# A change to a kernel

A Trainium2 kernel in raw Bass. Each change is traced through the code before it is run; then its result is given, and at the end why.

## The kernel

This version passes the check below. Parts that the changes do not touch are left out, as marked.

~~~python
from contextlib import ExitStack
import concourse.bass as bass
from concourse import mybir
P = 128
F32 = mybir.dt.float32
ALU = mybir.AluOpType
ACT = mybir.ActivationFunctionType
AX = mybir.AxisListType
EPS = 1e-5
def mamba_layer(nc, x, in_proj_w, conv_w, conv_b, x_proj_w, dt_proj_w, dt_proj_b, A_log, D, out_proj_w,
                ln_g, ln_b, bc_scratch, x_all, x_mid):
    B, L, DM = x.shape
# ... lines 13 to 15 left out
    T = B * L
    BLOCKS = T // P
    C = 512
    CHUNKS = T // C
    SEQ_CHUNKS = L // C
    CB = C // P
    HALVES = DIN // P
# ... lines 23 to 32 left out
    with ExitStack() as ctx:
        def sb(name, shape):
            return ctx.enter_context(nc.sbuf_tensor(name, shape, F32))
        def bank(name):
            return ctx.enter_context(nc.psum_tensor(name, [P, C], F32))
        def sem(name):
            return ctx.enter_context(nc.semaphore(name))
# ... lines 40 to 69 left out
        relu = sb("relu", [P, HALVES, C])
# ... lines 71 to 83 left out
        base = sb("base", [P, CB, P])
# ... lines 85 to 160 left out
        def _(sp):
            x_v = x.rearrange("b (n p) d -> p (b n) d", p=P)
            for i in range(BLOCKS // 8):
                sp.dma_start(x_all[:, 8 * i:8 * i + 8, :], x_v[:, 8 * i:8 * i + 8, :]).then_inc(x_in[i], 16)
            sp.wait_ge(zeroed, 1)
            sp.dma_start(w_xproj[:, :, 0:2 * N], x_proj_w[:, R:].rearrange("(h p) n -> p h n", p=P)).then_inc(weights_in, 16)
            sp.dma_start(w_xproj[:, :, 2 * N:2 * N + R], x_proj_w[:, 0:R].rearrange("(h p) n -> p h n", p=P)).then_inc(weights_in, 16)
            sp.dma_start(w_dt[2 * N:2 * N + R, :], dt_proj_w).then_inc(weights_in, 16)
            def bc_replicate(n):
                sp.wait_ge(bc_ready, n + 1)
                if not isinstance(n, int) or n >= 1:
                    sp.wait_ge(bcrep_landed, 64 * n)
                sp.dma_start(bc_scratch, bc[0:2 * N, :]).then_inc(scr_written, 16)
                sp.wait_ge(scr_written, 16 * n + 16)
                if not isinstance(n, int) or n >= 2:
                    sp.wait_ge(consts_ready, 1)
                    sp.wait_ge(mul_done, K * n - K)
                    sp.wait_ge(hc_done, K * n - K)
                src = bc_scratch.rearrange("(j s) t -> s j t", s=S)
                for st in range(S):
                    dst = bc_rep[DG * st:DG * st + DG, at(n % 2, 1), :, :].rearrange("p o j t -> p (o j) t")
                    sp.dma_start(dst, src[st:st + 1, :, :].broadcast_to([DG, 2 * J, C])).then_inc(bcrep_landed, 16)
            def delta_replicate(n, half):
                sp.wait_ge(consts_ready, 1)
                if half == 0:
                    sp.wait_ge(delta_ready, n + 1)
                if not isinstance(n, int) or n >= 1:
                    sp.wait_ge(exp_done, K * n - K + (K // HALVES) * (half + 1))
# ... lines 189 to 195 left out
            def body(f, first, second, finish):
                if second:
                    sp.wait_ge(consts_ready, 1)
# ... lines 199 to 202 left out
            sp.wait_ge(x1_done, CHUNKS)
            if x_mid is not None:
                sp.dma_start(x_mid.rearrange("b (n p) d -> p (b n) d", p=P), x_all[:, :, :]).then_inc(mid_out, 16)
                sp.wait_ge(mid_out, 16)
        @block.gpsimd
        def _(pool):
# ... lines 209 to 226 left out
            for st in range(S):
                g.affine_select(out=gather[:, :], in_=gather[:, :], compare_op=ALU.not_equal, fill=1.0, base=-DG * st,
                                pattern=[[-1, DG]], channel_multiplier=1).then_inc(gather_step, 1)
# ... lines 230 to 242 left out
            def softplus_sum(n):
# ... lines 244 to 246 left out
                g.tensor_tensor(flat, ln[:, :, :], flat, ALU.subtract).then_inc(d1_done, 1)
                pool.wait_ge(d1_done, n + 1)
                g.tensor_tensor(flat, flat, e[:, :, :], ALU.add).then_inc(d2_done, 1)
                pool.wait_ge(d2_done, n + 1)
                g.tensor_tensor(flat, flat, relu[:, :, :], ALU.add).then_inc(delta_ready, 1)
            softplus_sum(0)
            def body(f, first, second, finish):
                for gr in range(G):
# ... lines 255 to 264 left out
                    for j in range(J):
                        hk = h[:, at0 + j, :]
                        c_rep = bc_rep[:, at(f % 2, 1), J + j, :].rearrange("p o t -> p (o t)")
                        g.tensor_tensor(hk, hk, c_rep, ALU.mult).then_inc(hc_done, 1)
            walk(pool, body)
        @block.vector
        def _(dve):
            v = nc.vector
            def normalise(n):
                if not isinstance(n, int) or n >= 1:
                    dve.wait_ge(tr_done, n)
                for b in range(CB):
                    m = mv[:, at(n * CB + b, 1), 0]
                    sc = scale_n[:, at(n * CB + b, 1)]
                    last = v.tensor_scalar(xh[:, b, :], x_all[:, at(n * CB + b, 1), :].rearrange("p o d -> p (o d)"),
                                           m, sc, ALU.subtract, ALU.mult)
                last.then_inc(xh_ready, 1)
            def statistics(part, lo, hi):
# ... lines 283 to 292 left out
                v.tensor_scalar(var_eps[:, lo:hi], mv[:, lo:hi, 1], EPS, None, ALU.add).then_inc(vareps_ready, 1)
                dve.wait_ge(rstd_ready, part + 1)
                v.tensor_tensor(scale_n[:, lo:hi], mv[:, lo:hi, 1], rstd[:, lo:hi], ALU.mult).then_inc(ts_done, 1)
                dve.wait_ge(ts_done, 2 * part + 1)
                v.tensor_tensor(var2[:, lo:hi], scale_n[:, lo:hi], rstd[:, lo:hi], ALU.mult).then_inc(ts_done, 1)
                dve.wait_ge(ts_done, 2 * part + 2)
                v.tensor_scalar(var2[:, lo:hi], var2[:, lo:hi], EPS, None, ALU.add).then_inc(var2_ready, 1)
# ... lines 300 to 303 left out
                v.tensor_tensor(scale_n[:, lo:hi], rstd[:, lo:hi], rstd2[:, lo:hi], ALU.mult).then_inc(norm_ready, 1)
# ... lines 305 to 308 left out
            v.tensor_scalar(conv_b_half[:, :], conv_b_half[:, :], 0.5, None, ALU.mult).then_inc(halfbias_ready, 1)
            dve.wait_ge(aneg_ready, 1)
            v.tensor_scalar(a_neg[:, :, :], a_neg[:, :, :], -1.0, None, ALU.mult).then_inc(aneg_ready, 1)
# ... lines 312 to 319 left out
            def silu_u(n):
                dve.wait_ge(uact_done, 2 * n + 2)
                v.scalar_tensor_tensor(out=chunk_copy(u, n), in0=chunk_copy(zg, n), scalar=1.0, in1=chunk_copy(u, n),
                                       op0=ALU.add, op1=ALU.mult).then_inc(u_ready, 1)
            def silu_z(n):
                for half in range(HALVES):
                    z = zg[:, at(n % UZ, 1), half, :].rearrange("p o t -> p (o t)")
                    dve.wait_ge(zact_done, 2 * n + half + 1)
                    v.scalar_tensor_tensor(out=z, in0=z, scalar=1.0, in1=pa[half][:, :],
                                           op0=ALU.add, op1=ALU.mult).then_inc(zg_done, 1)
            def log1p_grid(n):
# ... lines 331 to 335 left out
                v.tensor_scalar(delta[:, :, :], e[:, :, :], 1.0, 1.0, ALU.add, ALU.subtract).then_inc(g_ready, 1)
            def delta_u(n):
                dve.wait_ge(delta_ready, n + 1)
                v.tensor_tensor(w[:, at(n % 2, 1), :, :].rearrange("p o h t -> p (o h) t"), delta[:, :, :],
                                u[:, at(n % UZ, 1), :, :].rearrange("p o h t -> p (o h) t"), ALU.mult).then_inc(w_ready, 1)
            def gate(f, half):
# ... lines 342 to 344 left out
                v.scalar_tensor_tensor(out=yg[:, half, :], in0=u[:, at(f % UZ, 1), half, :].rearrange("p o t -> p (o t)"),
                                       scalar=d_skip[:, half:half + 1], in1=y_ps[half][:, :],
                                       op0=ALU.mult, op1=ALU.add).then_inc(yv_done, 1)
                dve.wait_ge(yv_done, 2 * f + half + 1)
                v.scalar_tensor_tensor(out=yg[:, half, :], in0=yg[:, half, :], scalar=0.5,
                                       in1=zg[:, at(f % UZ, 1), half, :].rearrange("p o t -> p (o t)"),
                                       op0=ALU.mult, op1=ALU.mult).then_inc(yg_done, 1)
            def residual(f):
                dve.wait_ge(op_done, f + 1)
                dve.wait_ge(base_ready, f + 1)
                v.tensor_tensor(x_all[:, at(f * CB, CB), :], pa[1][:, :].rearrange("p (b d) -> p b d", b=CB),
                                base[:, :, :], ALU.add).then_inc(x1_done, 1)
            def mul(f, k):
# ... lines 358 to 364 left out
                v.tensor_tensor(dbu[k % 2][:, :], w_ps[gr % 2][:, :],
                                bc_rep[:, at(f % 2, 1), j, :].rearrange("p o t -> p (o t)"),
                                ALU.mult).then_inc(mul_done, 1)
            def scan(f, k):
# ... lines 369 to 375 left out
                v.tensor_tensor_scan(h[:, k % H_RING, :], da[:, k % DA_RING, :], dbu[k % 2][:, :],
                                     carry[:, at(slot(f), 1), k], ALU.mult, ALU.add).then_inc(scan_done, 1)
# ... lines 378 to 411 left out
        def _(act):
            a = nc.scalar
            act.dma_start(win[:, :], in_proj_w).then_inc(weights_in, 16)
            act.dma_start(delta[:, :, :].rearrange("p h t -> p (h t)"),
                          conv_w.rearrange("(o d) k -> o (d k)", o=1).broadcast_to([P, DIN * TAPS])).then_inc(weights_in, 16)
# ... lines 417 to 427 left out
            def norm_out(n):
                act.wait_ge(tr_done, n + 1)
                a.activation(xn_t[:, xn_cols(n, PAD)], pa[0][:, :], ACT.Identity, scale=g_col[:, :],
                             bias=b_col[:, :]).then_inc(xn_ready, 1)
            def tanh_u(n, half):
# ... lines 433 to 439 left out
                a.activation(th, pa[1 - half][:, :], ACT.Tanh, scale=0.5,
                             bias=conv_b_half[:, half:half + 1]).then_inc(uact_done, 1)
            def tanh_z(n, half):
# ... lines 443 to 445 left out
                a.activation(zg[:, at(n % UZ, 1), half, :].rearrange("p o t -> p (o t)"), pa[half][:, :],
                             ACT.Tanh, scale=0.5).then_inc(zact_done, 1)
            def bc_out(n):
# ... lines 449 to 452 left out
                a.activation(bc[:, :], pa[1][:, :], ACT.Identity).then_inc(bc_ready, 1)
            def softplus_parts(n):
                for half in range(HALVES):
# ... lines 456 to 459 left out
                    a.activation(relu[:, half, :], pa[1 - half][:, :], ACT.Relu,
                                 bias=dt_bias[:, half:half + 1]).then_inc(dact_done, 1)
                act.wait_ge(dact_done, 2 * n + 2)
                a.activation(e[:, :, :], ln[:, :, :], ACT.Exp, scale=-1.0).then_inc(e_ready, 1)
                act.wait_ge(e_ready, n + 1)
                a.activation(ln[:, :, :], e[:, :, :], ACT.Ln, bias=1.0).then_inc(ln_ready, 1)
            def base_out(f):
                if not isinstance(f, int) or f >= 1:
                    act.wait_ge(x1_done, f)
                for b in range(CB):
                    i = f * CB + b
                    last = a.activation(base[:, b, :], x_all[:, at(i, 1), :].rearrange("p o d -> p (o d)"), ACT.Identity,
                                        scale=scale_b[:, at(i, 1)], bias=shift_b[:, at(i, 1)])
                last.then_inc(base_ready, 1)
            def exp_tile(f, k):
# ... lines 475 to 479 left out
                a.activation(da[:, k % DA_RING, :], delta_rep[:, gr, :], ACT.Exp,
                             scale=a_rep[:, gr, j:j + 1]).then_inc(exp_done, 1)
# ... lines 482 to 515 left out
        def _(pe):
            t = nc.tensor
            def transpose_x(n):
                pe.wait_ge(xh_ready, n + 1)
                if not isinstance(n, int) or n >= 1:
# ... lines 521 to 524 left out
            def project_u(n, half):
                pe.wait_ge(xn_ready, n + 1)
                if not isinstance(n, int) or n >= 1:
# ... lines 528 to 532 left out
            def project_z(n):
                pe.wait_ge(uact_done, 2 * n + 2)
                for half in range(HALVES):
                    if half == 1 and (not isinstance(n, int) or n >= 3):
# ... lines 537 to 554 left out
            def spread_w(f, gr):
# ... lines 556 to 558 left out
                if not isinstance(f, int) or f >= 1 or gr >= 2:
# ... lines 560 to 562 left out
            def sum_states(f, pair):
                half = pair // 2
                pe.wait_ge(hc_done, K * f + 8 * pair + 8)
                if pair % 2 == 0 and (not isinstance(f, int) or f >= 1):
# ... lines 567 to 598 left out
            def body(f, first, second, finish):
                for gr in range(G):
# ... lines 601 to 609 left out
                    if finish and gr == 1:
# ... lines 611 to 615 left out
                    if finish and gr == 4:
# ... lines 617 to 624 left out
                        sum_states(f, (gr - 3) // 2)
                    if first and gr == 6:
                        project_z(f + 2)
            walk(pe, body)
# ... lines 629 to 647 stand in the diff
            return ctx.enter_context(nc.sbuf_tensor(name, shape, dt))
        def sem(name):
            return ctx.enter_context(nc.semaphore(name))
        w1_in = sb("w1_in", [P, E, FC, D])
        w2_in = sb("w2_in", [P, E, F])
# ... lines 653 to 672 stand in the diff
        f_var2 = sb("f_var2", [P, BLOCKS])
        f_half = sb("f_half", [P, BLOCKS])
        f_rstd = sb("f_rstd", [P, BLOCKS])
        f_rstd2 = sb("f_rstd2", [P, BLOCKS])
        feats = sb("feats", [P, BLOCKS, D])
# ... lines 678 to 683 left out
        neg_exp = sb("neg_exp", [P, BLOCKS])
        block_count = sb("block_count", [P, E, BLOCKS])
        upto = sb("upto", [P, E, BLOCKS])
        more = sb("more", [P, E, BLOCKS])
        tiles = sb("tiles", [P, E])
        tiles_upto = sb("tiles_upto", [P, E])
        start = sb("start", [P, E])
# ... lines 691 to 715 stand in the diff
        smallt_ready = sem("f_smallt_ready")
        wtr_done = sem("f_wtr_done")
        wev_done = sem("f_wev_done")
        fst_done = sem("f_fst_done")
# ... lines 720 to 725 left out
        fscale_done = sem("f_fscale_done")
        fsn_done = sem("f_fsn_done")
        feats_ready = sem("f_feats_ready")
        ftr_done = sem("f_ftr_done")
        ftev_done = sem("f_ftev_done")
        score_done = sem("f_score_done")
# ... lines 732 to 801 stand in the diff
                            pattern=[[1, P]], channel_multiplier=-1).then_inc(consts_done, 1)
            pool.wait_ge(fvar_done, 1)
# ... lines 804 to 826 stand in the diff
            for i in range(BLOCKS):
                last = v.bn_stats(f_stats[:, i, :], x_ext[:, i, 0:D])
            last.then_inc(fst_done, 1)
            dve.wait_ge(fst_done, 1)
# ... lines 831 to 834 left out
            v.tensor_scalar(f_var[:, :], f_mv[:, :, 1], EPS, None, ALU.add).then_inc(fvar_done, 1)
            v.tensor_copy(x_ext[:, :, MEAN], f_mv[:, :, 0])
            dve.wait_ge(frstd_done, 1)
            v.tensor_tensor(f_var2[:, :], f_mv[:, :, 1], f_rstd[:, :], ALU.mult).then_inc(fv1, 1)
            dve.wait_ge(fv1, 1)
            v.tensor_tensor(f_var2[:, :], f_var2[:, :], f_rstd[:, :], ALU.mult).then_inc(fv1, 1)
            dve.wait_ge(fv1, 2)
            v.tensor_scalar(f_var2[:, :], f_var2[:, :], EPS, None, ALU.add).then_inc(fvar2_done, 1)
            v.tensor_scalar(x_ext[:, :, SCALE_B], f_rstd[:, :], 1.0, None, ALU.add).then_inc(fscale_done, 1)
            v.scalar_tensor_tensor(out=x_ext[:, :, SHIFT_B], in0=f_mv[:, :, 0], scalar=-1.0, in1=f_rstd[:, :],
                                   op0=ALU.mult, op1=ALU.mult).then_inc(fscale_done, 1)
            for i in range(BLOCKS):
                last = v.tensor_scalar(feats[:, i, :], x_ext[:, i, 0:D], f_mv[:, i, 0:1], f_rstd[:, i:i + 1],
                                       ALU.subtract, ALU.mult)
                if i % CB == CB - 1:
# ... lines 850 to 858 stand in the diff
                steps[0] += 1
                ins.then_inc(route, 1)
                dve.wait_ge(route, steps[0])
            def over_blocks(ap):
                return ap.unsqueeze(1).broadcast_to([P, BLOCKS, E])
            def over_experts(ap, n):
                return ap.unsqueeze(2).broadcast_to([P, n, E])
            dve.wait_ge(score_done, CHUNKS)
            dve.wait_ge(route, 1)
            then(v.tensor_copy(score[:, :, :].rearrange("p b e -> p (b e)"), bk[6][:, 0:BLOCKS * E]))
            then(v.tensor_reduce(best[:, :], score[:, :, :], AX.X, ALU.max))
            then(v.tensor_tensor(less[:, :, :], score[:, :, :], over_experts(best[:, :], BLOCKS), ALU.is_lt))
            then(v.scalar_tensor_tensor(out=less[:, :, :], in0=less[:, :, :], scalar=float(E), in1=over_blocks(e_of[:, :]),
                                        op0=ALU.mult, op1=ALU.add))
            then(v.tensor_reduce(first[:, :], less[:, :, :], AX.X, ALU.min))
            v.tensor_tensor(onehot[:, :, :], over_blocks(e_of[:, :]), over_experts(first[:, :], BLOCKS),
                            ALU.is_equal).then_inc(onehot_ready, 1)
            dve.wait_ge(prefix_done, 2)
            then(v.tensor_copy(block_count[:, :, :], bk[5][:, 0:BLOCKS * E].rearrange("p (b e) -> p e b", e=E)))
            for e in range(E):
                last = v.tensor_tensor_scan(upto[:, e, :], ones[:, 0:BLOCKS], block_count[:, e, :], 0.0, ALU.mult, ALU.add)
            then(last)
            then(v.tensor_tensor(more[:, :, :], upto[:, :, BLOCKS - 1:BLOCKS].broadcast_to([P, E, BLOCKS]),
                                 rows_of[:, :].unsqueeze(1).broadcast_to([P, E, BLOCKS]), ALU.is_gt))
            then(v.tensor_reduce(tiles[:, :], more[:, :, :], AX.X, ALU.add))
            then(v.tensor_tensor_scan(tiles_upto[:, :], ones[:, 0:E], tiles[:, :], 0.0, ALU.mult, ALU.add))
            then(v.tensor_tensor(start[:, :], tiles_upto[:, :], tiles[:, :], ALU.subtract))
            then(v.tensor_scalar(start[:, :], start[:, :], float(P), None, ALU.mult))
            then(v.tensor_tensor(offset[:, :, :], upto[:, :, :], block_count[:, :, :], ALU.subtract))
            then(v.tensor_tensor(offset[:, :, :], offset[:, :, :], start[:, :].unsqueeze(2).broadcast_to([P, E, BLOCKS]), ALU.add))
            then(v.tensor_tensor(place[:, :, :], bk[4][:, 0:BLOCKS * E].rearrange("p (b e) -> p b e", e=E),
# ... lines 890 to 943 stand in the diff
            for i, src in enumerate((centroids, gamma, beta)):
                act.dma_start(small_in[:, i, :], src).then_inc(small_landed, 16)
            act.wait_ge(smallt_mm, 1)
            a.activation(small_t[:, :, :].rearrange("p i e -> p (i e)"), bk[7][:, 0:3 * E], ACT.Identity)\
             .then_inc(smallt_ready, 1)
            act.wait_ge(smallt_ready, 1)
            for n in range(2 * E):
                e = n // 2
                act.wait_ge(wtr_done, n + 1)
                if n % 2 == 0:
                    a.activation(w1_raw[:, e, :], bk[0][:, :], ACT.Identity)
# ... lines 955 to 960 stand in the diff
                    act.wait_ge(score_done, c - 1)
# ... lines 962 to 988 stand in the diff
        def _(pe):
            t = nc.tensor
            pe.wait_ge(consts_done, 1)
            pe.wait_ge(small_landed, 48)
# ... lines 993 to 998 stand in the diff
                    pe.wait_ge(wev_done, n - 1)
                if n == 0:
                    pe.wait_ge(w1_landed, 16)
                    pe.wait_ge(w2_landed, 16)
                for c in range(FC):
                    src = w1_in[:, e, c, :] if n % 2 == 0 else w2_in[:, e, P * c:P * c + P]
                    last = t.transpose(bk[n % 2][:, P * c:P * c + P], src, f_ident[:, :])
                last.then_inc(wtr_done, 1)
            def score_blocks(c):
                pe.wait_ge(ftev_done, c + 1)
                if c == 0:
                    pe.wait_ge(smallt_ready, 1)
                for b in range(CB):
                    i = CB * c + b
                    last = t.matmul(bk[6][:, E * i:E * i + E], feats_t[:, c % 2, P * b:P * b + P], small_t[:, 0, :],
                                    start=True, stop=True)
                last.then_inc(score_done, 1)
            for c in range(CHUNKS):
# ... lines 1017 to 1019 left out
                for b in range(CB):
                    last = t.transpose(bk[4 + c % 2][:, P * b:P * b + P], feats[:, CB * c + b, :], f_ident[:, :])
                last.then_inc(ftr_done, 1)
                if c:
                    score_blocks(c - 1)
            score_blocks(CHUNKS - 1)
            pe.wait_ge(onehot_ready, 1)
            flat = onehot[:, :, :].rearrange("p b e -> p (b e)")
            t.matmul(bk[4][:, 0:BLOCKS * E], before[:, :], flat, start=True, stop=True).then_inc(prefix_done, 1)
# ... lines 1029 to 1089 stand in the diff
def kernel(**inputs):
    import numpy as _np
    import concourse.bacc as _bacc
    from concourse.bass_utils import run_bass_kernel_spmd as _run
    nc = _bacc.Bacc("TRN2", target_bir_lowering=False, num_devices=1)
    arrays = {}
    def declare(name):
        a = _np.ascontiguousarray(inputs[name])
        arrays["in_" + name] = a
        return nc.dram_tensor("in_" + name, a.shape, F32, kind="ExternalInput").ap()
    mamba_inputs = [declare("L0_attn_" + n) for n in _MAMBA]
    ffn_inputs = [declare("L0_ffn_" + n) for n in _FFN]
    shape = inputs["L0_attn_x"].shape
    out = nc.dram_tensor("out", (shape[0] * shape[1], shape[2]), F32, kind="ExternalOutput").ap()
    program(nc, mamba_inputs, ffn_inputs, out)
    r = _run(nc, [arrays], core_ids=[0])
    return r.results[0]["out"].reshape(shape)
~~~

## The check

Each version is built for the chip and then run in the instruction-level simulator with its race detector on. The run must end, and the outputs must be finite and agree with the reference within bounds. A version can fail by a data race, a semaphore race, a deadlock, NaN or inf, wrong values, a read of memory that it has not written, or a refusal by the build. The simulator fills memory that was never written with NaN and refuses most reads of bytes that still belong to an earlier tile. The race detector takes semaphore waits and drains, with what follows from them, as order. Queue order serves between TensorE's matmuls and transposes, except in the row-tile case below; on another engine it does not order a compute instruction's write after an earlier compute instruction's read, whatever the distance. It also counts as data races, when nothing orders them, two engines on one PSUM bank and 32-partition quadrant, reads included; two matmuls from different row tiles of one tiling mode into one bank and quadrant; and two Pool instructions in which different Q7 cores both read or both write the same 16 partitions, the cores being counted from each operand's start partition. A wait on an engine's compute instruction covers its earlier compute instructions. Most reads of SBUF or PSUM bytes last written under another tensor's name are refused, padding included.

## Change 1, to the kernel above

~~~diff
--- before.py
+++ after.py
@@ -629,19 +629,22 @@
             sum_states(CHUNKS - 1, 3)
             pe.wait_ge(x1_done, CHUNKS - 1)
             project_out(CHUNKS - 1)
-def expert_layer(nc, x_ext, centroids, gamma, beta, W1, b1, W2, b2, sorted_rows, out):
+def expert_layer(nc, x_ext, centroids, gamma, beta, W1, b1, W2, b2, x_rows, out):
     F32, I32 = mybir.dt.float32, mybir.dt.int32
     U32 = mybir.dt.uint32
     E, F, D = W1.shape
     BLOCKS = x_ext.shape[1]
     T = BLOCKS * P
     EXT = x_ext.shape[2]
-    MEAN, SCALE_N, SCALE_B, SHIFT_B, ALPHA, ROW = range(D, D + 6)
+    MEAN, SCALE_N, SCALE_B, SHIFT_B = range(D, D + 4)
     MAX_TILES = (T + E * (P - 1)) // P
     FC = F // P
     CB = 512 // P
     CHUNKS = BLOCKS // CB
-    UNUSED = 1 << 20
+    UNUSED = 2 * T
+    RING = 6
+    W1_RING = 3
+    AHEAD = 4
     IndexOn = bass.IndirectOffsetOnAxis
     with ExitStack() as ctx:
         def sb(name, shape, dt=F32):
@@ -653,20 +656,24 @@
         w1_raw = sb("w1_raw", [P, E, F])
         w1_t = sb("w1_t", [P, E, F])
         w2_t = sb("w2_t", [P, E, FC, D])
-        bias1 = sb("bias1", [P, E, F])
+        b1_in = sb("b1_in", [E * FC, P])
+        bias1 = sb("bias1", [P, E, FC])
         bias2 = sb("bias2", [P, E, D])
         small_in = sb("small_in", [E, 3, D])
         small_t = sb("small_t", [P, 3, E])
-        zero_rows = sb("zero_rows", [P, EXT])
         f_ident = sb("f_ident", [P, P])
         before = sb("before", [P, P])
         ones = sb("ones", [P, P])
         io_e = sb("io_e", [P, E], I32)
         io_b = sb("io_b", [P, BLOCKS], I32)
         io_j = sb("io_j", [P, MAX_TILES], I32)
+        io_p = sb("io_p", [P, P], I32)
+        io_t = sb("io_t", [P, BLOCKS], I32)
         e_of = sb("e_of", [P, E])
         rows_of = sb("rows_of", [P, BLOCKS])
         tile_of = sb("tile_of", [P, MAX_TILES])
+        place_of = sb("place_of", [P, P])
+        id_of = sb("id_of", [P, BLOCKS])
         f_stats = sb("f_stats", [P, BLOCKS, 6])
         f_mv = sb("f_mv", [P, BLOCKS, 2])
         f_var = sb("f_var", [P, BLOCKS])
@@ -691,25 +698,33 @@
         offset = sb("offset", [P, E, BLOCKS])
         place = sb("place", [P, BLOCKS, E])
         slot_f = sb("slot_f", [P, BLOCKS])
-        slot_i = sb("slot_i", [P, BLOCKS], U32)
+        tile_at = sb("tile_at", [P, BLOCKS])
+        place_at = sb("place_at", [P, BLOCKS])
+        is_place = sb("is_place", [P, BLOCKS, P])
+        is_tile = sb("is_tile", [P, BLOCKS, MAX_TILES])
+        carried = sb("carried", [P, BLOCKS, 2, MAX_TILES])
+        alpha = sb("alpha", [P, BLOCKS])
+        alpha_at = sb("alpha_at", [P, MAX_TILES])
+        id_f = sb("id_f", [P, MAX_TILES])
+        id_in_f = sb("id_in_f", [P, MAX_TILES])
+        id_out = sb("id_out", [P, MAX_TILES], U32)
+        id_in = sb("id_in", [P, MAX_TILES], U32)
         passed = sb("passed", [P, MAX_TILES, E])
         expert_f = sb("expert_f", [P, MAX_TILES])
         expert_i = sb("expert_i", [P, MAX_TILES], I32)
-        rows = sb("rows", [P, MAX_TILES, EXT])
+        rows = sb("rows", [P, RING, EXT])
         xhat = sb("xhat", [P, 2, D])
+        w1_now = sb("w1_now", [P, W1_RING, F])
         xhat_t = sb("xhat_t", [P, 2, P])
-        hidden = sb("hidden", [P, 2, F])
         hidden_t = sb("hidden_t", [P, 2, F])
         base2 = sb("base2", [P, 2, D])
         y2 = sb("y2", [P, 2, D])
-        done_rows = sb("done_rows", [P, MAX_TILES, D])
+        done_rows = sb("done_rows", [P, RING, D])
         bk = [ctx.enter_context(nc.psum_tensor(f"f_bank{i}", [P, 512], F32)) for i in range(8)]
         w1_landed = sem("f_w1_landed")
         w2_landed = sem("f_w2_landed")
         bias_landed = sem("f_bias_landed")
         small_landed = sem("f_small_landed")
-        zero_ready = sem("f_zero_ready")
-        zero_landed = sem("f_zero_landed")
         setup_done = sem("f_setup_done")
         consts_done = sem("f_consts_done")
         smallt_mm = sem("f_smallt_mm")
@@ -732,70 +747,81 @@
         route = sem("f_route")
         onehot_ready = sem("f_onehot_ready")
         prefix_done = sem("f_prefix_done")
-        slot_ready = sem("f_slot_ready")
         expert_ready = sem("f_expert_ready")
-        ext_ready = sem("f_ext_ready")
         negexp_done = sem("f_negexp_done")
+        bias_ready = sem("f_bias_ready")
+        b1t_done = sem("f_b1t_done")
+        b1t_ready = sem("f_b1t_ready")
         bias_mm = sem("f_bias_mm")
-        bias_ready = sem("f_bias_ready")
-        scattered = sem("f_scattered")
-        rows_landed = sem("f_rows_landed")
+        ext_written = sem("f_ext_written")
+        place_ready = sem("f_place_ready")
+        carried_ready = sem("f_carried_ready")
+        ids_mm = sem("f_ids_mm")
+        ids_ready = sem("f_ids_ready")
+        rows_in = [sem(f"f_rows_in{i}") for i in range(RING)]
+        w1_copied = [sem(f"f_w1_copied{i}") for i in range(W1_RING)]
+        out_written = [sem(f"f_out_written{i}") for i in range(RING)]
+        up0_done = sem("f_up0_done")
+        up1_done = sem("f_up1_done")
+        relu0_done = sem("f_relu0_done")
+        relu1_done = sem("f_relu1_done")
         xhat_ready = sem("f_xhat_ready")
         xt_done = sem("f_xt_done")
         xtev_done = sem("f_xtev_done")
-        mm1_done = sem("f_mm1_done")
-        hid_ready = sem("f_hid_ready")
-        ht_done = sem("f_ht_done")
-        relu_done = sem("f_relu_done")
         mm2_done = sem("f_mm2_done")
         base2_ready = sem("f_base2_ready")
         y2_ready = sem("f_y2_ready")
         done_ready = sem("f_done_ready")
-        out_written = sem("f_out_written")
         block = ctx.enter_context(nc.Block())
         N_T = MAX_TILES
         def walk_tiles(eng, step):
-            step(0, 0, behind=False)
-            step(1, 1)
-            step(2, 0)
-            pairs = (N_T - 2) // 2
-            with eng.Fori(1, pairs) as k:
-                step(2 * k + 1, 1)
-                step(2 * k + 2, 0)
-            for i in range(2 * pairs + 1, N_T):
-                step(i, i % 2, ahead=i + 1 < N_T)
+            for i in range(RING):
+                step(i, i)
+            rounds = (N_T - 2) // RING
+            with eng.Fori(1, rounds) as k:
+                for u in range(RING):
+                    step(RING * k + u, u)
+            for i in range(RING * rounds, N_T):
+                step(i, i % RING)
+        def e_at(reg):
+            return bass.ds(reg, 1)
         @block.sync
         def _(sp):
             sp.dma_start(w1_in[:, :, :, :], W1.rearrange("e (c p) d -> p e c d", p=P)).then_inc(w1_landed, 16)
             sp.dma_start(w2_in[:, :, :], W2.rearrange("e d f -> d e f")).then_inc(w2_landed, 16)
-            sp.dma_start(bias1[:, :, :].rearrange("p e f -> p (e f)"),
-                         b1.rearrange("(o e) f -> o (e f)", o=1).broadcast_to([P, E * F])).then_inc(bias_landed, 16)
+            sp.dma_start(b1_in[:, :], b1.rearrange("e (c p) -> (e c) p", p=P)).then_inc(bias_landed, 16)
             sp.dma_start(bias2[:, :, :].rearrange("p e d -> p (e d)"),
                          b2.rearrange("(o e) d -> o (e d)", o=1).broadcast_to([P, E * D])).then_inc(bias_landed, 16)
-            sp.wait_ge(zero_ready, 1)
-            for i in range(MAX_TILES):
-                sp.dma_start(sorted_rows[P * i:P * i + P, :], zero_rows[:, :]).then_inc(zero_landed, 16)
-            sp.wait_ge(scattered, 16 * BLOCKS)
-            for i in range(0, MAX_TILES, 13):
-                n = min(13, MAX_TILES - i)
-                sp.dma_start(rows[:, i:i + n, :], sorted_rows[P * i:P * (i + n), :].rearrange("(j p) d -> p j d", p=P))\
-                  .then_inc(rows_landed, 16)
-            sp.wait_ge(out_written, 16 * N_T)
+            sp.wait_ge(fscale_done, 2)
+            sp.wait_ge(fsn_done, 1)
+            for i in range(0, BLOCKS, 8):
+                sp.dma_start(x_rows[P * i:P * (i + 8), :].rearrange("(b p) d -> p b d", p=P), x_ext[:, i:i + 8, :])\
+                  .then_inc(ext_written, 16)
+            sp.wait_ge(expert_ready, 1)
+            sp.wait_ge(wev_done, 2 * E)
+            def copy_w1(i, u):
+                sp.wait_ge(consts_done, 1)
+                if not isinstance(i, int) or i >= W1_RING:
+                    sp.wait_ge(up1_done, i - W1_RING + 1)
+                e = sp.value_load(expert_i[0:1, e_at(i)], min_val=0, max_val=E - 1)
+                sp.dma_start(w1_now[:, u % W1_RING, :], w1_t[:, e_at(e), :].rearrange("p o f -> p (o f)"))\
+                  .then_inc(w1_copied[u % W1_RING], 16)
+            walk_tiles(sp, copy_w1)
+            for u in range(RING):
+                sp.wait_ge(out_written[u], 16 * len(range(u, N_T, RING)))
         @block.gpsimd
         def _(pool):
             g = nc.gpsimd
-            g.memset(zero_rows[:, :], 0.0).then_inc(setup_done, 1)
             g.memset(f_half[:, :], -0.5)
             g.memset(f_ident[:, :], 0.0)
             g.memset(before[:, :], 1.0)
             g.memset(ones[:, :], 1.0)
-            g.memset(x_ext[:, :, ROW + 1:], 0.0)
             g.iota(io_e[:, :], [[1, E]], base=0, channel_multiplier=0)
             g.iota(io_b[:, :], [[P, BLOCKS]], base=0, channel_multiplier=0)
             g.iota(io_j[:, :], [[1, MAX_TILES]], base=0, channel_multiplier=0)
-            g.iota(x_ext[:, :, ROW].bitcast(I32), [[P, BLOCKS]], base=0, channel_multiplier=1).then_inc(setup_done, 1)
-            pool.wait_ge(setup_done, 2)
-            g.memset(zero_rows[:, ROW:ROW + 1].bitcast(I32), UNUSED).then_inc(zero_ready, 1)
+            g.iota(io_p[:, :], [[1, P]], base=0, channel_multiplier=0)
+            g.iota(io_t[:, :], [[P, BLOCKS]], base=-UNUSED, channel_multiplier=1).then_inc(setup_done, 1)
+            pool.wait_ge(setup_done, 1)
             g.affine_select(out=f_ident[:, :], in_=f_ident[:, :], compare_op=ALU.not_equal, fill=1.0, base=0,
                             pattern=[[-1, P]], channel_multiplier=1)
             g.affine_select(out=before[:, :], in_=before[:, :], compare_op=ALU.is_gt, fill=0.0, base=0,
@@ -804,23 +830,23 @@
             g.tensor_tensor(f_rstd[:, :], f_var[:, :], f_half[:, :], ALU.pow).then_inc(frstd_done, 1)
             pool.wait_ge(fvar2_done, 1)
             g.tensor_tensor(f_rstd2[:, :], f_var2[:, :], f_half[:, :], ALU.pow).then_inc(frstd2_done, 1)
-            pool.wait_ge(slot_ready, 1)
-            pool.wait_ge(ext_ready, 1)
-            pool.wait_ge(fsn_done, 1)
-            pool.wait_ge(fscale_done, 2)
-            pool.wait_ge(zero_landed, 16 * MAX_TILES)
-            for i in range(BLOCKS):
-                g.indirect_dma_start(out=sorted_rows, out_offset=IndexOn(slot_i[:, i:i + 1], 0),
-                                     in_=x_ext[:, i, :], in_offset=None).then_inc(scattered, 16)
+            def gather_rows(i):
+                u = i % RING
+                if i >= RING:
+                    pool.wait_ge(done_ready, i - RING + 1)
+                g.indirect_dma_start(out=rows[:, u, :], out_offset=None, in_=x_rows,
+                                     in_offset=IndexOn(id_in[:, i:i + 1], 0)).then_inc(rows_in[u], 16)
+            pool.wait_ge(ids_ready, 1)
+            pool.wait_ge(ext_written, 16 * (BLOCKS // 8))
+            for i in range(AHEAD):
+                gather_rows(i)
             for i in range(N_T):
+                if i + AHEAD < N_T:
+                    gather_rows(i + AHEAD)
                 pool.wait_ge(done_ready, i + 1)
-                if i % 13 == 0:
-                    pool.wait_ge(rows_landed, 48)
-                g.indirect_dma_start(out=out, out_offset=IndexOn(rows[:, i, ROW:ROW + 1].bitcast(U32), 0),
-                                     in_=done_rows[:, i, :], in_offset=None, bounds_check=T - 1,
-                                     oob_is_err=False).then_inc(out_written, 16)
-        def e_at(reg):
-            return bass.ds(reg, 1)
+                g.indirect_dma_start(out=out, out_offset=IndexOn(id_out[:, i:i + 1], 0),
+                                     in_=done_rows[:, i % RING, :], in_offset=None, bounds_check=T - 1,
+                                     oob_is_err=False).then_inc(out_written[i % RING], 16)
         @block.vector
         def _(dve):
             v = nc.vector
@@ -850,9 +876,11 @@
                     last.then_inc(feats_ready, 1)
             dve.wait_ge(frstd2_done, 1)
             v.tensor_tensor(x_ext[:, :, SCALE_N], f_rstd[:, :], f_rstd2[:, :], ALU.mult).then_inc(fsn_done, 1)
-            dve.wait_ge(setup_done, 2)
+            dve.wait_ge(setup_done, 1)
             v.tensor_copy(e_of[:, :], io_e[:, :])
             v.tensor_copy(rows_of[:, :], io_b[:, :])
+            v.tensor_copy(place_of[:, :], io_p[:, :])
+            v.tensor_copy(id_of[:, :], io_t[:, :])
             v.tensor_copy(tile_of[:, :], io_j[:, :]).then_inc(route, 1)
             steps = [1]
             def then(ins):
@@ -890,54 +918,77 @@
                                  offset[:, :, :].rearrange("p e b -> p b e"), ALU.add))
             then(v.tensor_tensor(place[:, :, :], place[:, :, :], onehot[:, :, :], ALU.mult))
             then(v.tensor_reduce(slot_f[:, :], place[:, :, :], AX.X, ALU.add))
-            v.tensor_copy(slot_i[:, :], slot_f[:, :]).then_inc(slot_ready, 1)
+            then(v.tensor_scalar(tile_at[:, :], slot_f[:, :], 1.0 / P, (1 - P) / (2 * P), ALU.mult, ALU.add))
+            then(v.tensor_scalar(tile_at[:, :], tile_at[:, :], float(1 << 23), float(1 << 23), ALU.add, ALU.subtract))
+            then(v.scalar_tensor_tensor(out=place_at[:, :], in0=tile_at[:, :], scalar=-float(P), in1=slot_f[:, :],
+                                        op0=ALU.mult, op1=ALU.add))
             dve.wait_ge(negexp_done, 1)
             then(v.tensor_scalar(neg_exp[:, :], neg_exp[:, :], 1.0, None, ALU.add))
-            v.reciprocal(x_ext[:, :, ALPHA], neg_exp[:, :]).then_inc(ext_ready, 1)
+            v.reciprocal(alpha[:, :], neg_exp[:, :])
+            then(v.tensor_tensor(is_tile[:, :, :], tile_of[:, :].unsqueeze(1).broadcast_to([P, BLOCKS, MAX_TILES]),
+                                 tile_at[:, :].unsqueeze(2).broadcast_to([P, BLOCKS, MAX_TILES]), ALU.is_equal))
+            for i, what in enumerate((id_of, alpha)):
+                v.tensor_tensor(carried[:, :, i, :], is_tile[:, :, :],
+                                what[:, :].unsqueeze(2).broadcast_to([P, BLOCKS, MAX_TILES]), ALU.mult)\
+                 .then_inc(carried_ready, 1)
+            for i in range(0, BLOCKS, 8):
+                v.tensor_tensor(is_place[:, i:i + 8, :], place_of[:, :].unsqueeze(1).broadcast_to([P, 8, P]),
+                                place_at[:, i:i + 8].unsqueeze(2).broadcast_to([P, 8, P]), ALU.is_equal)\
+                 .then_inc(place_ready, 1)
             then(v.tensor_tensor(passed[:, :, :], tiles_upto[:, :].unsqueeze(1).broadcast_to([P, MAX_TILES, E]),
                                  over_experts(tile_of[:, :], MAX_TILES), ALU.is_le))
             then(v.tensor_reduce(expert_f[:, :], passed[:, :, :], AX.X, ALU.add))
             then(v.tensor_scalar(expert_f[:, :], expert_f[:, :], float(E - 1), None, ALU.min))
             v.tensor_copy(expert_i[:, :], expert_f[:, :]).then_inc(expert_ready, 1)
+            dve.wait_ge(ids_mm, 1)
+            then(v.tensor_scalar(id_f[:, :], bk[6][:, 0:MAX_TILES], float(UNUSED), None, ALU.add))
+            then(v.tensor_scalar(id_in_f[:, :], id_f[:, :], float(T - 1), None, ALU.min))
+            v.tensor_copy(id_out[:, :], id_f[:, :])
+            v.tensor_copy(id_in[:, :], id_in_f[:, :]).then_inc(ids_ready, 1)
+            v.tensor_copy(alpha_at[:, :], bk[6][:, MAX_TILES:2 * MAX_TILES])
+            dve.wait_ge(b1t_ready, 1)
+            dve.wait_ge(bias_mm, 1)
+            v.tensor_tensor(bias1[:, :, :].rearrange("p e c -> p (e c)"), bk[2][:, 0:E * FC],
+                            bias1[:, :, :].rearrange("p e c -> p (e c)"), ALU.add).then_inc(bias_ready, 1)
+            dve.wait_ge(bias_ready, 1)
             dve.wait_ge(bias_landed, 32)
-            for e in range(E):
-                dve.wait_ge(bias_mm, e + 1)
-                v.tensor_tensor(bias1[:, e, :], bk[2 + e % 2][:, :], bias1[:, e, :], ALU.add).then_inc(bias_ready, 1)
-            dve.wait_ge(bias_ready, E)
             dve.wait_ge(expert_ready, 1)
-            def normalise(i, r):
+            def normalise(i, u):
+                dve.wait_ge(rows_in[u], 16 * (i // RING) + 16)
                 if not isinstance(i, int) or i >= 2:
                     dve.wait_ge(xt_done, i - 1)
-                v.tensor_scalar(xhat[:, r, :], rows[:, e_at(i), 0:D].rearrange("p o d -> p (o d)"),
-                                rows[:, e_at(i), MEAN], rows[:, e_at(i), SCALE_N], ALU.subtract, ALU.mult)\
-                 .then_inc(xhat_ready, 1)
-            def add_bias(i, r):
-                e = dve.value_load(expert_i[0:1, e_at(i)], min_val=0, max_val=E - 1)
-                dve.wait_ge(mm1_done, i + 1)
+                v.tensor_scalar(xhat[:, u % 2, :], rows[:, u, 0:D], rows[:, u, MEAN:MEAN + 1], rows[:, u, SCALE_N:SCALE_N + 1],
+                                ALU.subtract, ALU.mult).then_inc(xhat_ready, 1)
+            def relu(i, u, e):
+                dve.wait_ge(up1_done, i + 1)
                 if not isinstance(i, int) or i >= 2:
-                    dve.wait_ge(ht_done, i - 1)
-                v.tensor_tensor(hidden[:, r, :], bk[2 + r][:, :], bias1[:, e_at(e), :].rearrange("p o f -> p (o f)"),
-                                ALU.add).then_inc(hid_ready, 1)
-            def finish(i, r):
+                    dve.wait_ge(mm2_done, i - 1)
+                for c in range(FC // 2, FC):
+                    last = v.tensor_scalar(hidden_t[:, u % 2, P * c:P * c + P], bk[4 + u % 2][:, P * (c % 2):P * (c % 2) + P],
+                                           bias1[:, e_at(e), c], 0.0, ALU.add, ALU.max)
+                last.then_inc(relu1_done, 1)
+            def finish(i, u):
                 e = dve.value_load(expert_i[0:1, e_at(i)], min_val=0, max_val=E - 1)
                 dve.wait_ge(mm2_done, i + 1)
-                v.tensor_tensor(y2[:, r, :], bk[6 + r][:, 0:D], bias2[:, e_at(e), :].rearrange("p o f -> p (o f)"),
+                v.tensor_tensor(y2[:, u % 2, :], bk[6 + u % 2][:, 0:D], bias2[:, e_at(e), :].rearrange("p o f -> p (o f)"),
                                 ALU.add).then_inc(y2_ready, 1)
                 dve.wait_ge(y2_ready, i + 1)
                 dve.wait_ge(base2_ready, i + 1)
-                v.scalar_tensor_tensor(out=done_rows[:, e_at(i), :].rearrange("p o f -> p (o f)"), in0=y2[:, r, :],
-                                       scalar=rows[:, e_at(i), ALPHA], in1=base2[:, r, :],
-                                       op0=ALU.mult, op1=ALU.add).then_inc(done_ready, 1)
-            dve.wait_ge(rows_landed, 48)
-            def step(i, r, ahead=True, behind=True):
-                if ahead:
-                    normalise(i + 1, 1 - r)
-                add_bias(i, r)
-                if behind:
-                    finish(i - 1, 1 - r)
+                if not isinstance(i, int) or i >= RING:
+                    dve.wait_ge(out_written[u], 16 * (i // RING))
+                v.scalar_tensor_tensor(out=done_rows[:, u, :], in0=y2[:, u % 2, :], scalar=alpha_at[:, e_at(i)],
+                                       in1=base2[:, u % 2, :], op0=ALU.mult, op1=ALU.add).then_inc(done_ready, 1)
+            def step(i, u):
+                e = dve.value_load(expert_i[0:1, e_at(i)], min_val=0, max_val=E - 1)
+                relu(i, u, e)
+                if not isinstance(i, int) or i + 2 < N_T:
+                    normalise(i + 2, (u + 2) % RING)
+                if not isinstance(i, int) or i >= 1:
+                    finish(i - 1, (u - 1) % RING)
             normalise(0, 0)
+            normalise(1, 1)
             walk_tiles(dve, step)
-            finish(N_T - 1, (N_T - 1) % 2)
+            finish(N_T - 1, (N_T - 1) % RING)
         @block.scalar
         def _(act):
             a = nc.scalar
@@ -955,6 +1006,9 @@
                     a.activation(w1_t[:, e, :], bk[0][:, :], ACT.Identity, scale=small_t[:, 1, e:e + 1]).then_inc(wev_done, 1)
                 else:
                     a.activation(w2_t[:, e, :, :].rearrange("p c d -> p (c d)"), bk[1][:, :], ACT.Identity).then_inc(wev_done, 1)
+            act.wait_ge(b1t_done, 1)
+            a.activation(bias1[:, :, :].rearrange("p e c -> p (e c)"), bk[7][:, 256:256 + E * FC], ACT.Identity)\
+             .then_inc(b1t_ready, 1)
             for c in range(CHUNKS):
                 act.wait_ge(ftr_done, c + 1)
                 if c >= 2:
@@ -962,27 +1016,33 @@
                 a.activation(feats_t[:, c % 2, :], bk[4 + c % 2][:, :], ACT.Identity).then_inc(ftev_done, 1)
             act.wait_ge(route, 3)
             a.activation(neg_exp[:, :], best[:, :], ACT.Exp, scale=-1.0).then_inc(negexp_done, 1)
-            act.wait_ge(rows_landed, 48)
-            def to_columns(i, r):
+            act.wait_ge(bias_ready, 1)
+            def to_columns(i, u):
                 act.wait_ge(xt_done, i + 1)
                 if not isinstance(i, int) or i >= 2:
-                    act.wait_ge(mm1_done, i - 1)
-                a.activation(xhat_t[:, r, :], bk[r][:, 0:P], ACT.Identity).then_inc(xtev_done, 1)
-            def residual(i, r):
+                    act.wait_ge(up1_done, i - 1)
+                a.activation(xhat_t[:, u % 2, :], bk[u % 2][:, 0:P], ACT.Identity).then_inc(xtev_done, 1)
+            def residual(i, u):
+                act.wait_ge(rows_in[u], 16 * (i // RING) + 16)
                 if not isinstance(i, int) or i >= 2:
                     act.wait_ge(done_ready, i - 1)
-                a.activation(base2[:, r, :], rows[:, e_at(i), 0:D].rearrange("p o d -> p (o d)"), ACT.Identity,
-                             scale=rows[:, e_at(i), SCALE_B], bias=rows[:, e_at(i), SHIFT_B]).then_inc(base2_ready, 1)
-            def relu(i, r):
-                act.wait_ge(ht_done, i + 1)
+                a.activation(base2[:, u % 2, :], rows[:, u, 0:D], ACT.Identity,
+                             scale=rows[:, u, SCALE_B:SCALE_B + 1], bias=rows[:, u, SHIFT_B:SHIFT_B + 1]).then_inc(base2_ready, 1)
+            def relu(i, u, e):
+                act.wait_ge(consts_done, 1)
+                act.wait_ge(up0_done, i + 1)
                 if not isinstance(i, int) or i >= 2:
                     act.wait_ge(mm2_done, i - 1)
-                a.activation(hidden_t[:, r, :], bk[4 + r][:, :], ACT.Relu).then_inc(relu_done, 1)
-            def step(i, r, ahead=True, behind=True):
-                if ahead:
-                    to_columns(i + 1, 1 - r)
-                residual(i, r)
-                relu(i, r)
+                for c in range(FC // 2):
+                    last = a.activation(hidden_t[:, u % 2, P * c:P * c + P], bk[2 + u % 2][:, P * c:P * c + P], ACT.Relu,
+                                        bias=bias1[:, e_at(e), c])
+                last.then_inc(relu0_done, 1)
+            def step(i, u):
+                e = act.value_load(expert_i[0:1, e_at(i)], min_val=0, max_val=E - 1)
+                relu(i, u, e)
+                if not isinstance(i, int) or i + 1 < N_T:
+                    to_columns(i + 1, (u + 1) % RING)
+                residual(i, u)
             to_columns(0, 0)
             walk_tiles(act, step)
         @block.tensor
@@ -993,6 +1053,9 @@
             for i in range(3):
                 last = t.transpose(bk[7][:, E * i:E * i + E], small_in[:, i, :], f_ident[0:E, 0:E])
             last.then_inc(smallt_mm, 1)
+            pe.wait_ge(bias_landed, 32)
+            pe.wait_ge(smallt_ready, 1)
+            t.transpose(bk[7][:, 256:256 + E * FC], b1_in[:, :], f_ident[0:E * FC, 0:E * FC]).then_inc(b1t_done, 1)
             for n in range(2 * E):
                 e = n // 2
                 if n >= 2:
@@ -1029,61 +1092,63 @@
             t.matmul(bk[5][:, 0:BLOCKS * E], ones[:, :], flat, start=True, stop=True).then_inc(prefix_done, 1)
             pe.wait_ge(wev_done, 2 * E)
             for e in range(E):
-                if e >= 2:
-                    pe.wait_ge(bias_ready, e - 1)
-                t.matmul(bk[2 + e % 2][:, :], small_t[:, 2, e:e + 1].broadcast_to([P, P]), w1_raw[:, e, :],
-                         start=True, stop=True).then_inc(bias_mm, 1)
-            pe.wait_ge(bias_ready, E)
-            pe.wait_ge(expert_ready, 1)
-            def rows_t(i, r):
+                for c in range(FC):
+                    last = t.matmul(bk[2][:, FC * e + c:FC * e + c + 1], w1_raw[:, e, P * c:P * c + P], small_t[:, 2, e:e + 1],
+                                    start=True, stop=True)
+            last.then_inc(bias_mm, 1)
+            pe.wait_ge(carried_ready, 2)
+            for i in range(BLOCKS):
+                if i % 8 == 0:
+                    pe.wait_ge(place_ready, i // 8 + 1)
+                last = t.matmul(bk[6][:, 0:2 * MAX_TILES], is_place[:, i, :], carried[:, i, :, :].rearrange("p o j -> p (o j)"),
+                                start=(i == 0), stop=(i == BLOCKS - 1))
+            last.then_inc(ids_mm, 1)
+            pe.wait_ge(bias_ready, 1)
+            def rows_t(i, u):
                 pe.wait_ge(xhat_ready, i + 1)
                 if not isinstance(i, int) or i >= 2:
                     pe.wait_ge(xtev_done, i - 1)
-                t.transpose(bk[r][:, 0:P], xhat[:, r, :], f_ident[:, :]).then_inc(xt_done, 1)
-            def up(i, r):
+                t.transpose(bk[u % 2][:, 0:P], xhat[:, u % 2, :], f_ident[:, :]).then_inc(xt_done, 1)
+            def up(i, u):
+                pe.wait_ge(w1_copied[u % W1_RING], 16 * (i // W1_RING) + 16)
+                pe.wait_ge(xtev_done, i + 1)
+                for half, (read, done) in enumerate(((relu0_done, up0_done), (relu1_done, up1_done))):
+                    if not isinstance(i, int) or i >= 2:
+                        pe.wait_ge(read, i - 1)
+                    for c in range(FC // 2):
+                        f0 = (FC // 2 * half + c) * P
+                        last = t.matmul(bk[2 + 2 * half + u % 2][:, P * c:P * c + P],
+                                        w1_now[:, u % W1_RING, f0:f0 + P], xhat_t[:, u % 2, :],
+                                        start=True, stop=True)
+                    last.then_inc(done, 1)
+            def down(i, u):
                 e = pe.value_load(expert_i[0:1, e_at(i)], min_val=0, max_val=E - 1)
-                pe.wait_ge(xtev_done, i + 1)
-                if not isinstance(i, int) or i >= 2:
-                    pe.wait_ge(hid_ready, i - 1)
-                t.matmul(bk[2 + r][:, :], xhat_t[:, r, :], w1_t[:, e_at(e), :].rearrange("p o f -> p (o f)"),
-                         start=True, stop=True).then_inc(mm1_done, 1)
-            def hidden_columns(i, r):
-                pe.wait_ge(hid_ready, i + 1)
-                if not isinstance(i, int) or i >= 2:
-                    pe.wait_ge(relu_done, i - 1)
-                for c in range(FC):
-                    last = t.transpose(bk[4 + r][:, P * c:P * c + P], hidden[:, r, P * c:P * c + P], f_ident[:, :])
-                last.then_inc(ht_done, 1)
-            def down(i, r):
-                e = pe.value_load(expert_i[0:1, e_at(i)], min_val=0, max_val=E - 1)
-                pe.wait_ge(relu_done, i + 1)
+                pe.wait_ge(relu0_done, i + 1)
+                pe.wait_ge(relu1_done, i + 1)
                 if not isinstance(i, int) or i >= 2:
                     pe.wait_ge(y2_ready, i - 1)
                 for c in range(FC):
-                    last = t.matmul(bk[6 + r][:, 0:D], hidden_t[:, r, P * c:P * c + P],
+                    last = t.matmul(bk[6 + u % 2][:, 0:D], hidden_t[:, u % 2, P * c:P * c + P],
                                     w2_t[:, e_at(e), c, :].rearrange("p o f -> p (o f)"), start=(c == 0), stop=(c == FC - 1))
                 last.then_inc(mm2_done, 1)
-            def step(i, r, ahead=True, behind=True):
-                up(i, r)
-                if ahead:
-                    rows_t(i + 1, 1 - r)
-                if behind:
-                    down(i - 1, 1 - r)
-                hidden_columns(i, r)
+            def step(i, u):
+                up(i, u)
+                if not isinstance(i, int) or i + 1 < N_T:
+                    rows_t(i + 1, (u + 1) % RING)
+                if not isinstance(i, int) or i >= 1:
+                    down(i - 1, (u - 1) % RING)
             rows_t(0, 0)
             walk_tiles(pe, step)
-            down(N_T - 1, (N_T - 1) % 2)
+            down(N_T - 1, (N_T - 1) % RING)
 def program(nc, mamba_inputs, ffn_inputs, out):
     x = mamba_inputs[0]
     T, DM = x.shape[0] * x.shape[1], x.shape[2]
-    E = ffn_inputs[0].shape[0]
-    EXT = DM + 8
-    tiles = (T + E * (P - 1)) // P
+    EXT = DM + 4
     bc_scratch = nc.dram_tensor("bc_scratch", (32, 512), F32, kind="Internal").ap()
-    sorted_rows = nc.dram_tensor("sorted_rows", (tiles * P, EXT), F32, kind="Internal").ap()
+    x_rows = nc.dram_tensor("x_rows", (T, EXT), F32, kind="Internal").ap()
     with nc.sbuf_tensor("x_ext", [P, T // P, EXT], F32) as x_ext:
         mamba_layer(nc, *mamba_inputs, bc_scratch, x_ext[:, :, 0:DM], None)
-        expert_layer(nc, x_ext, *ffn_inputs, sorted_rows, out)
+        expert_layer(nc, x_ext, *ffn_inputs, x_rows, out)
 _MAMBA = ['x', 'in_proj_w', 'conv_w', 'conv_b', 'x_proj_w', 'dt_proj_w', 'dt_proj_b', 'A_log', 'D', 'out_proj_w',
           'ln_g', 'ln_b']
 _FFN = ['centroids', 'gamma', 'beta', 'W1', 'b1', 'W2', 'b2']
~~~

### Trace

1. Hunks in order.
- 629: `x_rows` replaces `sorted_rows`; `UNUSED = 2*T`, `RING = 6`, `W1_RING = 3`, `AHEAD = 4`.
- 653, 691: new `b1_in`, `bias1` [P,E,FC], id and place tiles, rings `rows`, `done_rows`, `w1_now`; `hidden` goes.
- 732: per-slot semaphores; `walk_tiles` in rounds of 6; SP stores `x_ext`, then copies `w1_t` into `w1_now` by `value_load`; Pool setup counts to 1.
- 804: Pool gathers by `id_in`, scatters by `id_out`.
- 850, 890: DVE builds `is_tile`, `carried`, `is_place`, ids, `alpha_at`, `bias1`; new `normalise`, `relu`, `finish`.
- 955, 962: ACT evacuates `bk[7]` into `bias1`; its `step` gains `act.value_load(expert_i...)`.
- 993: PE transposes `b1_in` into `bk[7][:, 256:]`.
- 1029: PE bias matmuls into `bk[2]`, id matmuls into `bk[6]`; `pe.wait_ge(expert_ready, 1)` is removed; `EXT = DM + 4`.

2. Sizes. The old `rows_landed, 48` means three DMAs of up to 13 tiles. Bank views give F = 512, D = 128, FC = 4. T and E are not printed. T = 4096, E = 8 gives `MAX_TILES` = 5112//128 = 39 = 3×13 and BLOCKS = 32, and these are used below. `rounds` = 37//6 = 6: tiles 0–5 static, k = 1..5 gives 6–35, tail 36–38. In the loop `normalise(i+2)` reaches 37, in range.

3. Who reads `expert_i`, and after what? The one writer is DVE: `v.tensor_copy(expert_i[:, :], expert_f[:, :]).then_inc(expert_ready, 1)`.
- SP: `sp.wait_ge(expert_ready, 1)` precedes `copy_w1`.
- DVE: `dve.wait_ge(expert_ready, 1)` precedes its loop.
- ACT has no wait on `expert_ready`, but has `act.wait_ge(bias_ready, 1)` before `to_columns(0, 0)`. `bias_ready` comes from the DVE add into `bias1`, issued after the `expert_i` copy. A wait on an engine's compute instruction covers its earlier compute instructions, so ACT's load is ordered.
- PE lost its wait but keeps `pe.wait_ge(bias_ready, 1)`, the same cover, and `up(0)` waits on `w1_copied[0]`, which follows SP's wait.

4. Does `bk[7]` collide? The new transpose waits `smallt_ready`, so ACT's read of columns 0:3E is complete. ACT reads 256:288 after `b1t_done`. The next PE write to `bk[7]` is `down(1)`, after `bias_ready`, which follows `b1t_ready`. `bias_landed, 32` is the full count of both DMAs. The transpose maps [32,128] to [128,32], column e·FC+c, matching `bias1`.

5. Does the id group in `bk[6]` overwrite scores still being read? DVE's score copy goes through `then`, long before `carried_ready`, and PE waits `carried_ready, 2`. The group writes 78 columns with `start` at i = 0 only. DVE reads `bk[6]` for `id_f` and `alpha_at` after `ids_mm`. The next write, `down(0)`, follows `bias_ready`, issued after the `alpha_at` copy. DVE's own `dve.wait_ge(bias_ready, 1)` also covers `alpha_at` before `finish` uses it.

6. `bk[2]`, `bk[4]`, `bk[5]` on reuse. The bias matmuls write `bk[2]` after `wev_done, 2*E`, which covers `w1_raw`; DVE reads after `bias_mm`; `up(0)` overwrites after `bias_ready`. DVE's routing reads of `bk[4]` and `bk[5]` precede `bias_ready`. In the loop ACT reads only banks 0–3 and DVE only 4–7. `up(i)` waits `relu0_done` and `relu1_done` at i−1, tile i−2's readers of the same parity bank. `rows_t(0)` writes `bk[0]` after `wev_done, 16`.

7. Same-engine reads on DVE. `place_of` and `id_of` are written before the `tile_of` copy that increments `route`, and `dve.wait_ge(route, 1)` covers them. `reciprocal(alpha)` has no increment, but the `then(...)` on `is_tile` covers it before `carried` reads it. `id_out` precedes `ids_ready`, which Pool waits for. `id_out` reads `id_f` after two `then` waits. `route, 3` on ACT is still the `best` reduce.

8. The `x_rows` store. All 132 columns are written: MEAN, SCALE_B and SHIFT_B precede the second `fscale_done`, SCALE_N increments `fsn_done`. Pool waits the full `ext_written`, 64. `id_in` is clamped to 4095.

9. Ring `rows`. `gather_rows(6)` is issued at i = 2 after `done_ready >= 1`. Slot 0's readers are `normalise(0)`, earlier on DVE than `finish(0)`, and ACT's `residual(0)`, covered by `base2_ready` inside `finish(0)`. Could `rows_in[0]` pass 16 before a waiter for 16 has waited? Both waiters precede `done_ready` 1, so not. Tile 38 uses slot 2 and waits 16·6+16 = 112, the seventh gather there.

10. Ring `done_rows`. `finish(6)` waits `out_written[0] >= 16`; the next scatter on slot 0 needs `done_ready >= 7`. In the loop at u = 0, `finish(6k−1, 5)` waits `16*((6k−1)//6)` = 16(k−1): 0 at k = 1 for tile 5, 16 for tile 11. SP ends on 112 for slots 0–2 and 96 for 3–5. Empty places hold 8192 and are dropped by `bounds_check`; real ids are unique across scatters.

11. Ring `w1_now`. Copy 3 waits `up1_done >= 1`, the last matmuls reading slot 0. Since 6 is a multiple of 3, `u % 3` equals `i % 3`. `up(38)` waits 16·12+16 = 208 on slot 2, thirteen copies. The weights are the stationary operand at a static address; only `w2_t`, the moving operand, takes a register offset, as before.

12. `xhat` with two ahead. `normalise(i+2)` waits `xt_done >= i+1`, the transpose of tile i. `to_columns(i)` waits `up1_done, i-1`. Both `relu`s wait `mm2_done, i-1` before overwriting `hidden_t`, in disjoint columns. `y2` for tile i is rewritten after `finish(i−2)` read it on DVE: PE's `down(i)` waits `relu1_done >= i+1`, from `relu(i)` in step i, issued after `finish(i−2)` in step i−1, and `finish(i)` waits `mm2_done`. That chain orders it.

13. A cycle? PE step i needs `to_columns(i)` from ACT step i−1, which needs `rows_t(i)` from PE step i−1. DVE step i needs `up(i)`, gather i+2 and `down(i−1)`. Pool issues gather i+2 at trip i−2 after `done_ready >= i−1−RING+... ` is settled and after scatter i−3, which needs `finish(i−3)` from step i−2; precisely the gather waits `done_ready >= i−3`. `residual(i)` needs `finish(i−2)`, from step i−1, needing only `residual(i−2)`. Every wait points backwards.

14. Values. For slot 0, (0 − 63.5)/128 = −0.496; adding 2^23 lands below 2^23 where spacing is 0.5: 8388607.504 rounds to 8388607.5, so `tile_at` = −0.5, provided the sum is held in fp32 between the two ALU stages. For tile 0 slots 0–31 give −0.496..−0.254, all rounding to −0.5. These tokens match no tile in `is_tile`, and `place_at` = slot+64. Their places sum to 0, get id 8192, and are never scattered. Slots 32–127 round to 0, and tiles ≥ 1 have positive arguments and round correctly. Expert 0's first 32 tokens, ids being unique, never reach `out`. The Trainium skill's VectorE page gives each slice an fp32 ALU, so the intermediate is fp32. Without that rounding `tile_at` would be fractional everywhere and more rows would be lost.

15. Weighing. No race, semaphore fault or cycle was found; register-offset scalars and the division of loop indices depend on the builder, which the Trainium skill does not cover. The fault of step 14 is certain on every schedule whenever the first expert with tokens fills tile 0: up to 32 rows of `out` stay unwritten. Unwritten memory holds NaN, so the output should come back non-finite; wrong values are the alternative if the output buffer starts zeroed.

Verdict before the run: it produces NaN or inf (chance of passing: 6 in 100).

### Result

The version produced NaN or inf.

~~~text
output 0 (2, 2048, 128): relative error nan (under 2e-2 is asked for); farthest at (0, 0, 0): nan for -75.42617797851562; 4096 of 524288 elements are not finite
~~~

## Trying a fix

Step 14 found this fault. The 4096 non-finite elements are 32 rows of 128, its slots 0 to 31, and (0, 0, 0) lies in an unwritten row. The repair needs whole-number spacing on both sides of the rounding constant; `3 << 22` gives that.

~~~diff
--- before.py
+++ after.py
@@ -920,5 +920,5 @@
             then(v.tensor_reduce(slot_f[:, :], place[:, :, :], AX.X, ALU.add))
             then(v.tensor_scalar(tile_at[:, :], slot_f[:, :], 1.0 / P, (1 - P) / (2 * P), ALU.mult, ALU.add))
-            then(v.tensor_scalar(tile_at[:, :], tile_at[:, :], float(1 << 23), float(1 << 23), ALU.add, ALU.subtract))
+            then(v.tensor_scalar(tile_at[:, :], tile_at[:, :], float(3 << 22), float(3 << 22), ALU.add, ALU.subtract))
             then(v.scalar_tensor_tensor(out=place_at[:, :], in0=tile_at[:, :], scalar=-float(P), in1=slot_f[:, :],
                                         op0=ALU.mult, op1=ALU.add))
~~~

At 12582912 fp32 spacing is 1 on both sides, so −0.496 rounds to 0 and 0.496 does too; no argument is a tie. Slots 0 to 31 then match tile 0 and `place_at` equals the slot. No wait, count or space changes. The remaining risk is a wrong finite value or a race that the NaN rows hid; the trace found none, so a pass is likely. Chance of passing: 92 in 100.

The patched version passed the check.

The patched version passed: all outputs are finite and within bounds, and no race or second fault came up. It was not run on a chip. The patch cures the fault by changing only a constant; it adds no wait and gives up no overlap or part of the change. The printed code shows no other place that rounds to a whole number this way; `log1p_grid` also adds and subtracts a constant, 1.0, but the change does not touch it. The forecast's ties and spacing hold when recounted.

## Why change 1 failed

The rule is fp32 arithmetic on the code's constants: adding 2^23 is sure to give a whole number only if the exact sum is at or above 2^23; just below it the sum can round to a half. Before the change `slot_f` went whole into `slot_i`, with no split into tile and place, so no such rounding was needed.

A chip would be harmed too (not run): the Trainium skill's VectorE: DVE Perf Modes page gives each slice an fp32 ALU, so the same rows would stay unwritten.

The trace in hindsight. Step 14 decided it, with the right cause, and the patched version bears it out.

Step 13 is false in "needing only `residual(i−2)`": `finish(i−2)` also waits `mm2_done >= i−1`, `y2_ready >= i−1` and, from tile 6 on, `out_written[u]`. These waits also point backwards, so no cycle follows. The same step leaves its bound `done_ready >= i−1−RING+...` unfinished; for gather i+2 the code gives i+3−`RING` = i−3, the value the step then states.

Step 2 guessed T and E. The output shape confirms T = 4096; E = 8 stays unprinted, and the tile counts in steps 9–11 rest on it.

The result settles step 14's proviso (the simulator rounds between the two stages) and step 15's doubts: the output starts as NaN, and the builder accepts the register-offset scalars and index division. The patched version's pass shows that the NaN rows hid no second fault that the check finds.

To carry over. Where a change rounds to an integer by adding and subtracting a large fp32 constant, compute the smallest argument by hand. With 2^23 a negative argument falls where the spacing is 0.5 and can round to a half, which then fails an `is_equal` match.
